# A change to a kernel

A Trainium2 kernel in raw Bass for eight cores. Each change is traced through the code before it is run; then its result is given, and at the end why.

## The inputs

From the reference program:

~~~python
kernel_name = 'mk_adaln_d1_jaxref_1024_bcaef6'
def setup_inputs(seed: int = 0):
    np.random.seed(seed)
    _w = jnp.asarray
    def _L0_attn_setup():
        import jax, jax.numpy as jnp
        import numpy as np
        B, S, H = (8, 1024, 1024)
        HEADS = 8
        HD = H // HEADS
        LAMBDA_INIT = 0.8
        LN_EPS = 1e-05
        key = jax.random.key(seed)
        ks = jax.random.split(key, 16)
        xavier = float(np.sqrt(6.0 / (H + H)))
        inp = {'hidden_states': jax.random.normal(ks[0], (B, S, H), dtype=jnp.float32), 'Wq': jax.random.uniform(ks[1], (H, H), jnp.float32, -xavier, xavier), 'bq': jnp.zeros((H,), jnp.float32), 'Wk': jax.random.uniform(ks[2], (H, H), jnp.float32, -xavier, xavier), 'bk': jnp.zeros((H,), jnp.float32), 'Wv': jax.random.uniform(ks[3], (H, H), jnp.float32, -xavier, xavier), 'bv': jnp.zeros((H,), jnp.float32), 'Wo': jax.random.uniform(ks[4], (H, H), jnp.float32, -xavier, xavier), 'bo': jnp.zeros((H,), jnp.float32), 'lambda_q1': 0.02 * jax.random.normal(ks[5], (HD,), jnp.float32), 'lambda_k1': 0.02 * jax.random.normal(ks[6], (HD,), jnp.float32), 'lambda_q2': 0.02 * jax.random.normal(ks[7], (HD,), jnp.float32), 'lambda_k2': 0.02 * jax.random.normal(ks[8], (HD,), jnp.float32), 'ln_w': jnp.ones((H,), jnp.float32), 'ln_b': jnp.zeros((H,), jnp.float32)}
        return inp
    _L0_attn_in = _L0_attn_setup()
    def _L0_ffn_setup():
        import jax, jax.numpy as jnp
        import numpy as np
        N_EMBD = 1024
        N_STATE = 4096
        key = jax.random.key(seed)
        k_x, k_w1, k_b1, k_w2, k_b2 = jax.random.split(key, 5)
        x = jax.random.normal(k_x, (4, 2048, N_EMBD), dtype=jnp.float32)
        w1 = jax.random.normal(k_w1, (N_EMBD, N_STATE), dtype=jnp.float32) * (1.0 / np.sqrt(N_EMBD))
        b1 = jax.random.normal(k_b1, (N_STATE,), dtype=jnp.float32) * 0.02
        w2 = jax.random.normal(k_w2, (N_STATE, N_EMBD), dtype=jnp.float32) * (1.0 / np.sqrt(N_STATE))
        b2 = jax.random.normal(k_b2, (N_EMBD,), dtype=jnp.float32) * 0.02
        return {'x': x, 'w1': w1, 'b1': b1, 'w2': w2, 'b2': b2}
    _L0_ffn_in = _L0_ffn_setup()
    _L0_c = _w((lambda *s: np.random.randn(*s).astype(np.float32) * 0.05)(8, 1024))
    _L0_wmod = _w((lambda *s: np.random.randn(*s).astype(np.float32) * 0.05)(1024, 6 * 1024) * (1024 ** -0.5))
    _d = {
        "L0_attn_hidden_states": _L0_attn_in["hidden_states"],
        "L0_attn_Wq": _L0_attn_in["Wq"],
        "L0_attn_bq": _L0_attn_in["bq"],
        "L0_attn_Wk": _L0_attn_in["Wk"],
        "L0_attn_bk": _L0_attn_in["bk"],
        "L0_attn_Wv": _L0_attn_in["Wv"],
        "L0_attn_bv": _L0_attn_in["bv"],
        "L0_attn_Wo": _L0_attn_in["Wo"],
        "L0_attn_bo": _L0_attn_in["bo"],
        "L0_attn_lambda_q1": _L0_attn_in["lambda_q1"],
        "L0_attn_lambda_k1": _L0_attn_in["lambda_k1"],
        "L0_attn_lambda_q2": _L0_attn_in["lambda_q2"],
        "L0_attn_lambda_k2": _L0_attn_in["lambda_k2"],
        "L0_attn_ln_w": _L0_attn_in["ln_w"],
        "L0_attn_ln_b": _L0_attn_in["ln_b"],
        "L0_ffn_w1": _L0_ffn_in["w1"],
        "L0_ffn_b1": _L0_ffn_in["b1"],
        "L0_ffn_w2": _L0_ffn_in["w2"],
        "L0_ffn_b2": _L0_ffn_in["b2"],
        "L0_c": _L0_c,
        "L0_wmod": _L0_wmod,
    }
    _x0 = _d["L0_attn_hidden_states"]
    _d["L0_attn_hidden_states"] = jax.random.normal(jax.random.fold_in(jax.random.key(seed), 1), (8, 4096, 1024), dtype=_x0.dtype)
    del _x0
    return _d
~~~

## The kernel

This version passes the check below. Parts that the changes do not touch are left out, as marked.

~~~python
import itertools
import numpy as np
from contextlib import ExitStack
import concourse.bass as bass
import concourse.mybir as mybir
from concourse.bass_utils import run_bass_kernel_spmd
F32 = mybir.dt.float32
BF16 = mybir.dt.bfloat16
AF = mybir.ActivationFunctionType
ALU = mybir.AluOpType
AXX = mybir.AxisListType.X
B, S, H, HEADS, HD, FF = 8, 4096, 1024, 8, 128, 4096
NT = S // 128
KT = H // 128
MT = FF // 128
CW = 512
NC = S // CW
QCW = 1024
NQC = S // QCW
NSEG = HEADS * NQC
NG = NSEG * NT
EPS = 1e-5
ISQ = float(1.0 / np.sqrt(HD))
LAMBDA_INIT = 0.8
OUT_SCALE = 1.0 - LAMBDA_INIT
NEG_HALF_LN_HD = float(-0.5 * np.log(HD))
R0 = 16512
RV = R0 + 65536
RW = RV + 33024
SL = [RW + 32768, RW + 49152, RW + 65536]
EX = SL[2] + 16384
AO = EX + 6144
SQ = AO + 4096
STG = SQ + 2048
CN = STG + 16384
C_C, C_BQ, C_BK, C_LNW, C_LNB, C_B1, C_L = 0, 8, 16, 24, 32, 40, 72
ORDER = [(h, qc) for h in range(6) for qc in range(NQC)]
ORDER += [(h, qc) for qc in range(NQC) for h in (6, 7)]
AVJ = [(0, 0), (0, 129), (0, 258), (1, 0), (1, 129), (1, 258), (2, 0), (2, 129)]
LAG = 3
class Waits:
    def __init__(self, engine):
        self.engine = engine
        self.passed = {}
    def wait_ge(self, sem, value):
        if self.passed.get(sem.name, 0) < value:
            self.engine.wait_ge(sem, value)
            self.passed[sem.name] = value
def use(atoms, after, before=()):
    return list(before), list(atoms), list(after)
def proj_use(h, c, w, after):
    return use([[("proj", h, c, w, kt)] for kt in range(KT)], [("proj_out", h, c, w)] + after)
def proj_uses(h, between):
    for c in range(NC):
        yield proj_use(h, c, 0, [] if c else [("square", h, c, 0)])
        if c:
            yield use([[("norm", h, c - 1)]], [("norm_out", h, c - 1), ("square", h, c, 0)])
        yield proj_use(h, c, 1, [("square", h, c, 1)])
        yield from between.get(c, ())
    yield use([[("norm", h, NC - 1)]], [("norm_out", h, NC - 1), ("bound_a", h)])
def bound_uses(h):
    yield use([[("bound_t", h)]], [("bound_t_out", h)])
    yield use([[("bound_b", h)]], [])
def mod2_use(j):
    load = [("mod2_load", j + 1)] if j < 7 else []
    atoms = [[("mod2", j, i, kt) for i in (i2, i2 + 1) for kt in range(KT)] for i2 in (0, 2)]
    return use(atoms, load + [("mod2_out", j)])
def head_uses(h):
    between = {1: [mod2_use(2 * h)], 5: [mod2_use(2 * h + 1)]} if h < 4 else {}
    if h >= 1:
        between[0] = bound_uses(h + 1)
    yield from proj_uses(h + 2, between)
def fold_uses():
    for ch in range(2):
        for i in range(2):
            yield use([[("wo_fold", ch, i, kt)] for kt in range(KT)],
                      [("wo_fold_out", ch, i, 0)] + [("later", ("wo_fold_out", ch, 1, n)) for n in range(1, KT)
                                             if i])
def tile_uses(t):
    def more(n, *steps):
        return list(steps) if t + n < NT else []
    def back(n, *steps):
        return list(steps) if t >= n else []
# ... lines 84 to 91 left out
FOLD_IT = 24 * NT + 14
TILE_IT = 26 * NT + 13
AT = {0: [("mod2_load", 0)], 24 * NT: [("wo_load",)],
# ... lines 95 to 103 left out
    def __init__(self, steps):
        self.steps, self.todo = steps, []
        self.atoms = self.after = None
        self.pause, self.credit, self.end = 0, 0.0, 0
    def give(self, uses, end):
        self.todo += uses
        self.end = end
    def left(self):
        return sum(len(a) for _, a, _ in self.todo) + len(self.atoms or ())
    def begin(self):
        before, self.atoms, self.after = self.todo.pop(0)
        self.atoms = list(self.atoms)
        self.steps.extend(before)
    def atom(self):
        self.steps.extend(self.atoms.pop(0))
        if not self.atoms:
            self.steps.extend(self.after)
            self.atoms = None
            self.pause = 2
# ... lines 123 to 141 left out
    def rest(self):
        while self.todo or self.atoms:
            if self.atoms is None:
                self.begin()
            self.atom()
        self.pause = 0
# ... lines 148 to 150 left out
    tiles = list(range(NT))
# ... lines 152 to 187 left out
        for _, atoms, after in tile_uses(t):
# ... lines 189 to 197 left out
USE_OF = {"proj": 4, "norm": 3, "bound_t": 2, "bound_b": 2, "mod2": 2, "wo_fold": 3, "wo": 3}
# ... lines 199 to 210 left out
        bank = next(cycle)
# ... lines 212 to 216 left out
def build_nc():
    nc = bass.Bass("TRN2", target_bir_lowering=False)
    def din(name, shape):
        return nc.dram_tensor(name, shape, F32, kind="ExternalInput").ap()
# ... lines 221 to 229 left out
    out_d = nc.dram_tensor("out", [S, H], F32, kind="ExternalOutput").ap()
    ao_scr = nc.dram_tensor("ao_scr", [S, H], BF16, kind="Internal").ap()
    x1_scr = nc.dram_tensor("x1_scr", [S, H], F32, kind="Internal").ap()
    g_scr = nc.dram_tensor("g_scr", [2, H], F32, kind="Internal").ap()
    h2_scr = nc.dram_tensor("h2_scr", [S, H], BF16, kind="Internal").ap()
    w2b = nc.dram_tensor("w2b", [FF, H], BF16, kind="Internal").ap()
    root = ExitStack()
    def at(name, n, dt, off, parts=128):
        return nc.alloc_sbuf_tensor_at(name, [parts, n], dt, offset=off)
# ... lines 239 to 259 left out
    sqA = [at("sqA%d" % i, CW, BF16, AO + 2048 + 1024 * i) for i in range(4)]
# ... lines 261 to 281 left out
    def const(name, n, dt):
        size = -(-n * (2 if dt == BF16 else 4) // 32) * 32
        t = at(name, n, dt, cn_off[0])
        cn_off[0] += size
        return t
    ident_b = const("ident_b", 128, BF16)
    p2m7 = const("p2m7", 128, F32)
# ... lines 289 to 297 left out
    nhl_c = const("nhl_c", 1, F32)
# ... lines 299 to 301 left out
    nk2 = [const("nk2_%d" % i, 2, BF16) for i in range(2)]
    bnd = [const("bnd%d" % i, 4, F32) for i in range(2)]
    bst = const("bst", 8 * 6, F32)
    mvA = [const("mvA%d" % i, 8, F32) for i in range(2)]
    rsA = [const("rsA%d" % i, 4, F32) for i in range(2)]
    nmA = [const("nmA%d" % i, 4, F32) for i in range(2)]
# ... lines 308 to 313 left out
    sc = [root.enter_context(nc.psum_tensor("sc%d" % i, [128, 1024], F32)) for i in range(2)]
    bk = [root.enter_context(nc.psum_tensor("bk%d" % i, [128, 512], F32)) for i in range(4)]
    def bank(i):
        if i < 4:
            return sc[i // 2][:, (i % 2) * 512:(i % 2 + 1) * 512]
        return bk[i - 4][:, :]
    def bank_bf(i):
        return bank(i).bitcast(BF16)
    def sem(name):
        return root.enter_context(nc.semaphore(name))
# ... lines 324 to 327 left out
    d_wv = [sem("d_wv%d" % i) for i in range(4)]
# ... lines 329 to 339 left out
    d_hf = [sem("d_hf%d" % i) for i in range(2)]
    d_xf = [sem("d_xf%d" % i) for i in range(4)]
    d_so = [sem("d_so%d" % i) for i in range(4)]
    s_const = sem("const")
    s_ident = sem("ident")
    p_start, v_start, a_start = sem("p_start"), sem("v_start"), sem("a_start")
    v_bn, v_mv, a_ln, a_rs, g_nm = (sem(n) for n in ("v_bn", "v_mv", "a_ln", "a_rs", "g_nm"))
    v_h, a_h = sem("v_h"), sem("a_h")
    p_T, v_hT, a_hT = sem("p_T"), sem("v_hT"), sem("a_hT")
    p_qk1, a_qk1, g_sq1, p_nm1 = (sem(n) for n in ("p_qk1", "a_qk1", "g_sq1", "p_nm1"))
    v_nk, p_bt = sem("v_nk"), sem("p_bt")
    v_wvc, p_v, v_v, g_ones = sem("v_wvc"), sem("p_v"), sem("v_v"), sem("g_ones")
    v_b0, v_b1, a_b2, p_b3, a_b4, v_b5 = (sem("bnd%d" % i) for i in range(6))
    p_sc, a_exp, p_av01, p_av, v_rec, v_av = (
        sem(n) for n in ("p_sc", "a_exp", "p_av01", "p_av", "v_rec", "v_av"))
    p_use, v_use, a_use = sem("p_use"), sem("v_use"), sem("a_use")
    v_sq, v_tg, v_gate, v_lnr, v_gab, v_ga = (
        sem(n) for n in ("v_sq", "v_tg", "v_gate", "v_lnr", "v_gab", "v_ga"))
# ... lines 358 to 362 left out
        sem(n) for n in ("v_hm", "g_gbb", "g_xb", "p_u", "a_u", "p_y", "v_y", "v_f"))
# ... lines 364 to 366 left out
    def done_pe(key):
        return uses[key][0] + 1
    def emptied(key):
        return use_sem[uses[key][2]], uses[key][3]
    last_proj = ("proj", 7, NC - 1, 1)
    def wait_x1(e, t):
        e.wait_ge(*emptied(("wo", t, 1)))
    def wait_hT(e, c, kt):
        if kt < 2:
            e.wait_ge(v_hT, c + 1)
        else:
            e.wait_ge(a_hT, 3 * c + kt // 2)
    def wait_h(e, t):
        c, i = t // 4, t % 4
        if i < 2:
            e.wait_ge(v_h, 2 * c + i + 1)
        else:
            e.wait_ge(a_h, 2 * c + i - 1)
    def wait_kq(e, h, what, c):
        if h < 2:
            e.wait_ge(a_qk1, 4 * c + 2 * h + what + 1)
        else:
            s, n = emptied(("proj", h, c, what))
            e.wait_ge(s, n)
    def wait_use(e, key):
        e.wait_ge(p_use, done_pe(key))
    def wait_bank(e, key):
        before = uses[key][4]
        b = uses[key][1]
        if before is not None:
            s, n = emptied(before)
            e.wait_ge(s, n)
        elif b == 7:
            e.wait_ge(a_b4, 2)
        else:
            e.wait_ge(a_exp, NG)
    wvv = wv_st[:, :].rearrange("p (k n) -> p k n", k=KT)
    Wvd = Wv_d[:, :].rearrange("(k p) n -> p k n", p=128)
    wm1v = wm1[:, :].rearrange("p (k n) -> p k n", k=KT)
    Wkqd = [d[:, :].rearrange("(k p) n -> p k n", p=128) for d in (Wk_d, Wq_d)]
    def seg_of(g):
        return ORDER[g // NT]
    def av_out(m, b):
        n = 3 if b < 2 else 2
        return n, bk[b][:, 0:129 * n].rearrange("p (j c) -> p j c", c=129)
    def tensor_program(tensor):
        pe = Waits(tensor)
        def mm(out, lhsT, rhs, start, stop):
            return tensor.matmul(out, lhsT, rhs, start=start, stop=stop, skip_group_check=True)
        pe.wait_ge(d_vec, 160)
        pe.wait_ge(s_ident, 1)
        mm(bank(7)[:, 0:76], rows[:, :], ident_f[0:76, 0:76], True, True).then_inc(p_start, 1)
        pe.wait_ge(v_start, 2)
        pe.wait_ge(s_const, 2)
        mm(bank(7)[:, 80:82], p2m7[:, :], lam4[:, 0:2], True, True).then_inc(p_start, 1)
        def transposes(c):
            pe.wait_ge(v_h, 2 * c + 2)
            pe.wait_ge(a_h, 2 * c + 2)
            for kp in range(4):
                b = kp
                if c and kp == 0:
                    pe.wait_ge(v_hT, c)
                elif c:
                    pe.wait_ge(a_hT, 3 * (c - 1) + kp)
                if b in (2, 3) and c > LAG + 1:
                    pe.wait_ge(v_v, 4 * (c - LAG - 1))
                for k2 in range(2):
                    kt = 2 * kp + k2
                    for i in range(4):
                        ins = tensor.transpose(
                            bank_bf(b)[:, k2 * 512 + i * 128:k2 * 512 + (i + 1) * 128],
                            h_bf[i][:, kt * 128:(kt + 1) * 128], ident_b[:, :])
                ins.then_inc(p_T, 1)
        def norms(c):
            for h in range(2):
                for w in range(2):
                    n = 4 * c + 2 * h + w
                    pe.wait_ge(g_sq1, n + 1)
                    if c == 0:
                        pe.wait_ge(v_start, 6)
                    for i in range(4):
                        col = NT * w + 4 * c + i
                        ins = mm(bank(6 + h)[:, col:col + 1], sqA[2 * h + w][:, i * 128:(i + 1) * 128],
                                 ones64[:, 0:1], True, True)
                    ins.then_inc(p_nm1, 1)
        def bound_t(h, b):
            return mm(bank(b)[0:2, 128:256], nk2[h % 2][:, 0:2], ident_b[:, :], True, True)
        def bound_b(h, b):
            return mm(bank(b)[:, 256:257], p2m7[0:2, :], bnd[h % 2][0:2, 2:3], True, True)
        def qk_first(c, h):
            for w in range(2):
                n = 4 * c + 2 * h + w
                b = 4 + w
                if n >= 2:
                    pe.wait_ge(a_qk1, n - 1)
                pe.wait_ge(d_wa, 32)
                for kt in range(KT):
                    wait_hT(pe, c, kt)
                    i = mm(bank(b), W01[w][:, kt * 256 + h * 128:kt * 256 + (h + 1) * 128],
                           hT[:, kt * S + c * CW:kt * S + (c + 1) * CW], kt == 0, kt == KT - 1)
                i.then_inc(p_qk1, 1)
        def v_proj(c):
            pe.wait_ge(v_wvc, KT)
            for i in range(4):
                t = 4 * c + i
                b = 2 + i % 2
                ct = min(c + LAG + 1, NC - 1)
                pe.wait_ge(a_hT, 3 * ct + b)
                if t >= 2:
                    pe.wait_ge(v_v, t - 1)
                for kt in range(KT):
                    ins = mm(bank(b), hT[:, kt * S + t * 128:kt * S + (t + 1) * 128],
                             Wvc[:, kt * CW:(kt + 1) * CW], kt == 0, kt == KT - 1)
                ins.then_inc(p_v, 1)
        pe.wait_ge(a_start, 1)
        transposes(0)
        for j in range(16):
            pe.wait_ge(d_wm[j // 4], 16)
            for kt in range(KT):
                i = mm(bank(6)[:, j:j + 1], wm1[:, kt * 2048 + j * 128:kt * 2048 + (j + 1) * 128],
                       silu_T[:, kt:kt + 1], kt == 0, kt == KT - 1)
        i.then_inc(p_start, 1)
        for c in range(NC):
            qk_first(c, 0)
            if c >= 1:
                norms(c - 1)
            if c + 1 < NC:
                transposes(c + 1)
            qk_first(c, 1)
            if c >= LAG:
                v_proj(c - LAG)
        norms(NC - 1)
        v_proj(NC - LAG)
        for h in range(2):
            pe.wait_ge(v_nk, h + 1)
            bound_t(h, 6 + h).then_inc(p_bt, 1)
        v_proj(NC - LAG + 1)
        for h in range(2):
            pe.wait_ge(a_b2, h + 1)
            bound_b(h, 6 + h).then_inc(p_b3, 1)
        for c in range(NC - LAG + 2, NC):
            v_proj(c)
        def av_bank(g, b):
            h, qc = seg_of(g)
            kt = g % NT
            for j in range(3 * b, min(3 * b + 3, 8)):
                off = AVJ[j][1]
                i = mm(bk[b][:, off:off + 129], expT[g % 4][:, j * 128:(j + 1) * 128],
                       v_aug[:, kt * 516 + (h % 4) * 129:kt * 516 + (h % 4 + 1) * 129],
                       kt == 0 and off == 0, kt == NT - 1)
            if b == 2:
                i.then_inc(p_av, 1)
            elif kt == NT - 1:
                i.then_inc(p_av01, 1)
# ... lines 521 to 550 left out
        for step in steps:
# ... lines 552 to 590 left out
            elif kind == "proj":
# ... lines 592 to 597 left out
                if kt == KT - 1:
                    i.then_inc(p_use, 1)
            elif kind == "norm":
                _, h, c = step
                wait_bank(pe, step)
                for w in range(2):
                    pe.wait_ge(v_sq, 2 * NC * (h - 2) + 2 * c + w + 1)
                    for i in range(4):
                        ins = mm(bank(7)[:, 4 * w + i:4 * w + i + 1],
                                 sqF[w][:, i * 128:(i + 1) * 128], ones64[:, 0:1], True, True)
                ins.then_inc(p_use, 1)
            elif kind == "bound_t":
                h = step[1]
                wait_bank(pe, step)
                pe.wait_ge(v_nk, h + 1)
                bound_t(h, 7).then_inc(p_use, 1)
            elif kind == "bound_b":
                h = step[1]
                wait_bank(pe, step)
                pe.wait_ge(a_b2, h + 1)
                bound_b(h, 7).then_inc(p_use, 1)
            elif kind == "mod2":
                _, j, i, kt = step
                if kt == 0 and i == 0:
                    wait_bank(pe, step[:2])
                    pe.wait_ge(d_wms, 16 * (j + 1))
                ins = mm(bank(7)[:, i:i + 1], wms[:, kt * 512 + i * 128:kt * 512 + (i + 1) * 128],
                         silu_T[:, kt:kt + 1], kt == 0, kt == KT - 1)
                if (i, kt) == (3, KT - 1):
                    ins.then_inc(p_use, 1)
            elif kind == "wo_fold":
                _, ch, i, kt = step
# ... lines 630 to 636 left out
                if kt == KT - 1:
                    ins.then_inc(p_use, 1)
            elif kind == "wo":
                _, t, ch, kt = step
# ... lines 641 to 659 left out
    def scalar_program(scalar):
        sa = Waits(scalar)
        def act(out, in_, fn, bias=0.0, scale=1.0):
            return scalar.activation(out, in_, fn, bias=bias, scale=scale)
        scalar.dma_start(bvbc[:, :], bv_d[:].partition_broadcast(128)).then_inc(d_bv, 16)
        sa.wait_ge(v_start, 1)
        act(silu_T[:, :], vecT[:, C_C:C_C + 8], AF.Silu).then_inc(a_start, 1)
        sa.wait_ge(p_start, 2)
        act(lam4[:, 2:4], bank(7)[:, 80:82], AF.Exp, scale=128.0).then_inc(a_start, 1)
        def rstd(c):
            mvv = mvA[c % 2][:, :].rearrange("p (i s) -> p i s", s=2)
            sa.wait_ge(v_mv, 4 * c + 4)
            sa.wait_ge(s_const, 2)
            act(rsA[c % 2][:, :], mvv[:, :, 1], AF.Ln, bias=eps_c[:, 0:1]).then_inc(a_ln, 1)
            sa.wait_ge(a_ln, c + 1)
            act(rsA[c % 2][:, :], rsA[c % 2][:, :], AF.Exp, scale=-0.5).then_inc(a_rs, 1)
        def norm(c):
            sa.wait_ge(g_nm, 2 * c + 2)
            if c:
                sa.wait_ge(p_T, 4 * c)
            for i in (2, 3):
                act(h_bf[i][:, :], xr[(4 * c + i) % 8][:, :], AF.Identity,
                    bias=nmA[c % 2][:, i:i + 1], scale=rsA[c % 2][:, i:i + 1]).then_inc(a_h, 1)
        def hT_out(c):
            for kp in range(1, 4):
                b = kp
                sa.wait_ge(p_T, 4 * c + kp + 1)
                sa.wait_ge(v_start, 6)
                for k2 in range(2):
                    kt = 2 * kp + k2
                    i = act(hT[:, kt * S + c * CW:kt * S + (c + 1) * CW],
                            bank_bf(b)[:, k2 * 512:(k2 + 1) * 512], AF.Identity,
                            bias=saT[:, kt:kt + 1], scale=caT[:, kt:kt + 1])
                i.then_inc(a_hT, 1)
        def qk_out(c, h):
            for w, (dst, col) in enumerate(((kS[h], C_BK), (qS[h], C_BQ))):
                sa.wait_ge(p_qk1, 4 * c + 2 * h + w + 1)
                act(dst[:, c * CW:(c + 1) * CW], bank(4 + w), AF.Identity,
                    bias=vecT[:, col + h:col + h + 1]).then_inc(a_qk1, 1)
        rstd(0)
        norm(0)
        hT_out(0)
        rstd(1)
        norm(1)
        for c in range(NC):
            qk_out(c, 0)
            if c + 1 < NC:
                hT_out(c + 1)
            qk_out(c, 1)
            if c + 2 < NC:
                rstd(c + 2)
                norm(c + 2)
        def bound_ln(h):
            sa.wait_ge(v_b1, h + 1)
            act(bnd[h % 2][0:2, 2:3], bnd[h % 2][0:2, 1:2], AF.Ln).then_inc(a_b2, 1)
        def bound_exp(h, b):
            return act(bnd[h % 2][:, 3:4], bank(b)[:, 256:257], AF.Exp, bias=nhl_c[:, 0:1], scale=64.0)
        for h in range(2):
            bound_ln(h)
        for h in range(2):
            sa.wait_ge(p_b3, h + 1)
            bound_exp(h, 6 + h).then_inc(a_b4, 1)
        def gelu(b, mt):
            n = MT * b + mt
            sa.wait_ge(p_u, n + 1)
            act(g_sb[mt][:, :], bank(n % 3), AF.Gelu,
                bias=vecT[:, C_B1 + mt:C_B1 + mt + 1]).then_inc(a_u, 1)
        for step in steps:
            kind = step[0]
            if kind == "qk":
                g = step[1]
                h, qc = seg_of(g)
                sa.wait_ge(p_sc, g + 1)
                sa.wait_ge(v_b5, h + 1)
                if g >= 4:
                    sa.wait_ge(p_av, g - 3)
                act(expT[g % 4][:, :], sc[g % 2][:, :], AF.Exp, bias=Bneg[:, h:h + 1],
                    scale=ISQ).then_inc(a_exp, 1)
            elif kind == "bound_t_out":
                bound_ln(step[1])
            elif kind == "bound_b":
                wait_use(sa, step)
                bound_exp(step[1], 7).then_inc(a_use, 1)
            elif kind == "up":
                gelu(step[1], step[2])
        for b in range(1, NC):
            for mt in range(MT):
                gelu(b, mt)
    def vector_program(vector):
        ve = Waits(vector)
        def tt(out, a, b, op):
            return vector.tensor_tensor(out, a, b, op)
        def ts(out, a, s1, s2, op0, op1=None):
            if op1 is None:
                return vector.tensor_scalar(out, a, s1, None, op0)
            return vector.tensor_scalar(out, a, s1, s2, op0, op1)
        def stt(out, a, s, b, op0, op1):
            return vector.scalar_tensor_tensor(out, a, s, b, op0, op1)
        ve.wait_ge(s_const, 1)
        ts(ident_f[:, :], iota_t[:, :], 0.0, None, ALU.is_equal)
        ts(ident_b[:, :], iota_t[:, :], 0.0, None, ALU.is_equal).then_inc(s_ident, 1)
        ve.wait_ge(p_start, 1)
        vector.tensor_copy(vecT[:, :], bank(7)[:, 0:76]).then_inc(v_start, 1)
        lv = vecT[:, C_L:C_L + 4].rearrange("p (a b) -> p a b", b=2)
        ve.wait_ge(v_start, 1)
        tt(lam4[:, 0:2], lv[:, :, 0], lv[:, :, 1], ALU.mult).then_inc(v_start, 1)
        ve.wait_ge(a_start, 2)
        tt(lam4[:, 4:5], lam4[:, 2:3], lam4[:, 3:4], ALU.subtract).then_inc(v_start, 1)
        ve.wait_ge(v_start, 3)
        ts(lamneg[:, :], lam4[:, 4:5], LAMBDA_INIT, -1.0, ALU.add, ALU.mult).then_inc(v_start, 1)
        ve.wait_ge(v_start, 4)
        ve.wait_ge(d_bv, 16)
        stt(bveff[:, :], bvbc[:, CW:H], lamneg[:, 0:1], bvbc[:, 0:CW], ALU.mult,
            ALU.add).then_inc(v_start, 1)
        def stats(c, tiles):
            for i in tiles:
                t = 4 * c + i
                x = xr[t % 8]
                ve.wait_ge(d_x[t % 8], 16 * (t // 8 + 1))
                vector.bn_stats(bst[:, 12 * i:12 * i + 6], x[:, 0:512])
                vector.bn_stats(bst[:, 12 * i + 6:12 * i + 12], x[:, 512:1024]).then_inc(v_bn, 1)
                ve.wait_ge(v_bn, t + 1)
                vector.bn_aggr(mvA[c % 2][:, 2 * i:2 * i + 2],
                               bst[:, 12 * i:12 * i + 12]).then_inc(v_mv, 1)
        def norm(c):
            ve.wait_ge(a_rs, c + 1)
            if c:
                ve.wait_ge(p_T, 4 * c)
            for i in range(2):
                ts(h_bf[i][:, :], xr[(4 * c + i) % 8][:, :], mvA[c % 2][:, 2 * i:2 * i + 1],
                   rsA[c % 2][:, i:i + 1], ALU.subtract, ALU.mult).then_inc(v_h, 1)
        def hT_out(c):
            ve.wait_ge(p_T, 4 * c + 1)
            ve.wait_ge(v_start, 6)
            for kt in range(2):
                i = ts(hT[:, kt * S + c * CW:kt * S + (c + 1) * CW],
                       bank_bf(0)[:, kt * 512:(kt + 1) * 512], caT[:, kt:kt + 1],
                       saT[:, kt:kt + 1], ALU.mult, ALU.add)
            i.then_inc(v_hT, 1)
        def wv_combine(q):
            ve.wait_ge(d_wv[q], 16)
            ve.wait_ge(v_start, 4)
            for kt in (2 * q, 2 * q + 1):
                stt(Wvc[:, kt * CW:(kt + 1) * CW], wvv[:, kt, CW:H], lamneg[:, 0:1],
                    wvv[:, kt, 0:CW], ALU.mult, ALU.add).then_inc(v_wvc, 1)
        def v_out(c, tiles=range(4)):
            ve.wait_ge(v_start, 5)
            for i in tiles:
                t = 4 * c + i
                ve.wait_ge(p_v, t + 1)
                tt(v_aug[:, t * 516:(t + 1) * 516].rearrange("p (j c) -> p j c", j=4)[:, :, 0:128],
                   bank(2 + i % 2).rearrange("p (j c) -> p j c", j=4),
                   bveff[:, :].rearrange("p (j c) -> p j c", j=4), ALU.add).then_inc(v_v, 1)
        def part_max(h, norms):
            vector.reduce_max(nk2[h % 2][:, 0:2], norms.rearrange("p (w n) -> p w n", w=2),
                              axis=AXX).then_inc(v_nk, 1)
        def bound_max(h, b):
            return vector.reduce_max(bnd[h % 2][0:2, 0:1], bank(b)[0:2, 128:256], axis=AXX)
        def bound_clamp(h):
            r = h % 2
            ts(bnd[r][0:2, 1:2], bnd[r][0:2, 0:1], 1e-30, None, ALU.max).then_inc(v_b1, 1)
        stats(0, range(4))
        norm(0)
        ve.wait_ge(p_start, 3)
        vector.tensor_copy(saT[:, :], bank(6)[:, 0:8])
        ts(caT[:, :], bank(6)[:, 8:16], 1.0, None, ALU.add).then_inc(v_start, 1)
        hT_out(0)
        stats(1, range(4))
        norm(1)
        for c in range(NC):
            if c + 2 < NC:
                stats(c + 2, range(2))
            if c + 1 < NC:
                hT_out(c + 1)
            if c + 2 < NC:
                stats(c + 2, range(2, 4))
            if c == LAG:
                wv_combine(2)
                wv_combine(3)
            if c >= LAG:
                v_out(c - LAG, range(2))
            if c + 2 < NC:
                norm(c + 2)
            if c >= LAG:
                v_out(c - LAG, range(2, 4))
            if c == LAG - 1:
                wv_combine(0)
                wv_combine(1)
        ve.wait_ge(p_nm1, 4 * NC)
        for h in range(2):
            part_max(h, bank(6 + h)[:, 0:2 * NT])
        v_out(NC - LAG)
        for h in range(2):
            ve.wait_ge(p_bt, h + 1)
            bound_max(h, 6 + h).then_inc(v_b0, 1)
            ve.wait_ge(v_b0, h + 1)
            bound_clamp(h)
        v_out(NC - LAG + 1)
        for h in range(2):
            ve.wait_ge(a_b4, h + 1)
            ts(Bneg[:, h:h + 1], bnd[h][:, 3:4], -1.0, None, ALU.mult).then_inc(v_b5, 1)
        for c in range(NC - LAG + 2, NC):
            v_out(c)
        def row_stats(o, src, mv, s_bn, s_mv, n):
            vector.bn_stats(bst[:, o:o + 6], src[:, 0:512])
            vector.bn_stats(bst[:, o + 6:o + 12], src[:, 512:1024]).then_inc(s_bn, 1)
            ve.wait_ge(s_bn, n)
            vector.bn_aggr(mv[:, :], bst[:, o:o + 12]).then_inc(s_mv, 1)
        def modulate(b):
            ve.wait_ge(d_hf[b % 2], 16 * (b // 2 + 1))
            for kt in range(KT):
                v = h2F[b % 2][:, kt * CW:(kt + 1) * CW]
                i = ts(v, v, cbT[:, kt:kt + 1], sbT[:, kt:kt + 1], ALU.mult, ALU.add)
            i.then_inc(v_hm, 1)
        n_gab = 0
        for step in steps:
# ... lines 876 to 901 left out
            elif kind == "square":
# ... lines 903 to 906 left out
                if (h, c) != (2, 0):
                    wait_use(ve, ("norm", h, c - 1) if c else ("norm", h - 1, NC - 1))
                tt(sqF[w][:, :], dst[:, cs], dst[:, cs], ALU.mult).then_inc(v_sq, 1)
            elif kind == "norm_out":
                _, h, c = step
                wait_use(ve, ("norm", h, c))
                vector.tensor_copy(
                    nall[h % 2][:, :].rearrange("p (w n) -> p w n", w=2)[:, :, 4 * c:4 * c + 4],
                    bank(7)[:, 0:8].rearrange("p (w i) -> p w i", w=2)).then_inc(v_use, 1)
            elif kind == "bound_a":
                h = step[1]
                ve.wait_ge(*emptied(("norm", h, NC - 1)))
                part_max(h, nall[h % 2][:, :])
            elif kind == "bound_t_out":
                h = step[1]
                wait_use(ve, ("bound_t", h))
                bound_max(h, 7).then_inc(v_use, 1)
                ve.wait_ge(*emptied(("bound_t", h)))
                bound_clamp(h)
            elif kind == "bound_b":
                h = step[1]
                ve.wait_ge(*emptied(step))
                ts(Bneg[:, h:h + 1], bnd[h % 2][:, 3:4], -1.0, None, ALU.mult).then_inc(v_b5, 1)
            elif kind == "mod2_out":
                j = step[1]
                wait_use(ve, ("mod2", j))
                if j < 2:
                    vector.tensor_copy(sbT[:, 4 * j:4 * j + 4], bank(7)[:, 0:4]).then_inc(v_use, 1)
                elif j < 4:
                    ts(cbT[:, 4 * j - 8:4 * j - 4], bank(7)[:, 0:4], 1.0, None,
                       ALU.add).then_inc(v_use, 1)
                else:
                    if j > 4:
                        ve.wait_ge(d_g[(j - 1) % 2], 16 * ((j - 1) // 2 - 1))
                    ts(tg[0][:, :], bank(7)[:, 0:4], 0.0, 2.0, ALU.is_ge, ALU.mult)
                    vector.tensor_copy(tg[1][:, :], bank(7)[:, 0:4]).then_inc(v_use, 1)
                    ve.wait_ge(*emptied(("mod2", j)))
                    stt(tg[1][:, :], tg[1][:, :], -1.0, tg[1][:, :], ALU.mult,
# ... lines 945 to 1011 left out
        for t in range(NT):
            if t % 4 == 0 and 4 <= t < NT - 4:
                modulate(t // 4 + 1)
            for ch in range(2):
                n = 2 * t + ch
                cs = slice(ch * 512, (ch + 1) * 512)
                ve.wait_ge(p_y, n + 1)
                tt(yt[ch][:, :], bank(3 + n % 4), gb_b[:, cs], ALU.mult).then_inc(v_y, 1)
                ve.wait_ge(v_y, n + 1)
                ve.wait_ge(g_xb, t + 1)
                tt(x1f[t % 4][:, cs], x1f[t % 4][:, cs], yt[ch][:, :], ALU.add).then_inc(v_f, 1)
    def gpsimd_program(gpsimd):
        po = Waits(gpsimd)
        gpsimd.iota(iota_t[:, :], pattern=[[-1, 128]], base=0, channel_multiplier=1,
                    allow_small_or_imprecise_dtypes=True).then_inc(s_const, 1)
        gpsimd.memset(p2m7[:, :], 2.0 ** -7)
        gpsimd.memset(ones64[:, :], 1.0)
        gpsimd.memset(eps_c[:, :], EPS)
        gpsimd.memset(nh_c[:, :], -0.5)
        gpsimd.memset(nhl_c[:, :], NEG_HALF_LN_HD).then_inc(s_const, 1)
        for j in range(4):
            if j == 3:
                for i in range(2):
                    gpsimd.dma_start(W01[i][:, :].rearrange("p (k n) -> p k n", k=KT),
                                     Wkqd[i][:, :, 0:256]).then_inc(d_wa, 16)
            gpsimd.dma_start(wm1v[:, :, j * 512:(j + 1) * 512],
                             wmod_d[:, j * 512:(j + 1) * 512].rearrange("(k p) n -> p k n", p=128)
                             ).then_inc(d_wm[j], 16)
        def rstd(c):
            mvv = mvA[c % 2][:, :].rearrange("p (i s) -> p i s", s=2)
            po.wait_ge(a_rs, c + 1)
            gpsimd.tensor_tensor(nmA[c % 2][:, :], mvv[:, :, 0], rsA[c % 2][:, :],
                                 ALU.mult).then_inc(g_nm, 1)
            po.wait_ge(g_nm, 2 * c + 1)
            gpsimd.tensor_scalar(nmA[c % 2][:, :], nmA[c % 2][:, :], -1.0, None,
                                 ALU.mult).then_inc(g_nm, 1)
        def squares(c, h):
            for w, dst in enumerate((kS[h], qS[h])):
                n = 4 * c + 2 * h + w
                src = dst[:, c * CW:(c + 1) * CW]
                po.wait_ge(a_qk1, n + 1)
                if c:
                    po.wait_ge(p_nm1, n - 3)
                gpsimd.tensor_tensor(sqA[2 * h + w][:, :], src, src, ALU.mult).then_inc(g_sq1, 1)
        rstd(0)
        rstd(1)
        for c in range(NC):
            squares(c, 0)
            squares(c, 1)
            if c + 2 < NC:
                rstd(c + 2)
        po.wait_ge(v_wvc, KT)
        gpsimd.memset(v_aug[:, :].rearrange("p (t c) -> p t c", c=129)[:, :, 128:129],
                      1.0).then_inc(g_ones, 1)
        po.wait_ge(v_h, 2 * NC)
        po.wait_ge(a_h, 2 * NC)
        for i in range(2):
            gpsimd.dma_start(Wre[i][:, :].rearrange("p (k n) -> p k n", k=KT),
                             Wkqd[i][:, :, 256:H]).then_inc(d_wb, 16)
        n_rt = 0
        for step in steps:
            kind = step[0]
            if kind == "mod2_load":
                j = step[1]
                col = (3 * H, 4 * H, 2 * H, 5 * H)[j // 2] + (j % 2) * 512
                if j:
                    wait_use(po, ("mod2", j - 1))
                else:
                    po.wait_ge(p_T, 4 * NC)
                gpsimd.dma_start(wms[:, :].rearrange("p (k n) -> p k n", k=KT),
                                 wmod_d[:, col:col + 512].rearrange("(k p) n -> p k n", p=128)
# ... lines 1083 to 1136 left out
        for t in range(NT):
            po.wait_ge(d_xf[t % 4], 16 * (t // 4 + 1))
            gpsimd.tensor_tensor(x1f[t % 4][:, :], x1f[t % 4][:, :], gbb2[:, :],
                                 ALU.add).then_inc(g_xb, 1)
    def sync_program(sync):
        sp = Waits(sync)
        for off, n, d in ((C_C, 8, c_d), (C_BQ, 8, bq_d), (C_BK, 8, bk_d), (C_LNW, 8, lnw_d),
                          (C_LNB, 8, lnb_d), (C_B1, 32, b1_d)):
            sync.dma_start(rows[off:off + n, :], d[:].rearrange("(k p) -> k p", p=128)).then_inc(d_vec, 16)
        for i, d in enumerate((lq1_d, lk1_d, lq2_d, lk2_d)):
            sync.dma_start(rows[C_L + i:C_L + i + 1, :], d[None, :]).then_inc(d_vec, 16)
        def x_first(c):
            for i in range(4):
                t = 4 * c + i
                if t >= 8:
                    wait_h(sp, t - 8)
                if c:
                    sp.wait_ge(d_wm[3], 16)
                sync.dma_start(xr[t % 8][:, :], x_d[t * 128:(t + 1) * 128, :]).then_inc(d_x[t % 8], 16)
        x_first(0)
        x_first(1)
        for c in range(2, NC):
            x_first(c)
            if c in (4, 5):
                for q in (2 * c - 8, 2 * c - 7):
                    sync.dma_start(wvv[:, 2 * q:2 * q + 2, :],
                                   Wvd[:, 2 * q:2 * q + 2, :]).then_inc(d_wv[q], 16)
        def h2_load(b):
            for t in range(4 * b, 4 * b + 4):
                sp.wait_ge(d_h2[t % 3], 16 * (t // 3 + 1))
            if b >= 2:
                sp.wait_ge(p_u, MT * (b - 1))
            elif b == 1:
                sp.wait_ge(p_av, NG)
                for m in (NSEG - 2, NSEG - 1):
                    sp.wait_ge(d_ao[m % 2], 16 * (m // 2 + 1))
            else:
                sp.wait_ge(p_sc, 24 * NT)
            sync.dma_start_transpose(h2F[b % 2][:, :].rearrange("p (k n) -> p k n", k=KT),
                                     h2_scr[b * CW:(b + 1) * CW, :]).then_inc(d_hf[b % 2], 16)
        for step in steps:
# ... lines 1178 to 1255 left out
        def x1_load(t):
            if t >= 4:
                sp.wait_ge(d_so[t % 4], 16 * (t // 4))
            sync.dma_start(x1f[t % 4][:, :], x1_scr[t * 128:(t + 1) * 128, :]).then_inc(d_xf[t % 4], 16)
# ... lines 1260 to 1282 left out
_NC_CACHE = None
def kernel(**inputs):
    global _NC_CACHE
    if _NC_CACHE is None:
        _NC_CACHE = build_nc()
# ... lines 1288 to 1325 left out
~~~

## The check

Each version is built for the chip and then run in the instruction-level simulator with its race detector on. The run must end, and the outputs must be finite and agree with the reference within bounds. A version can fail by a data race, a semaphore race, a deadlock, NaN or inf, wrong values, a read of memory that it has not written, or a refusal by the build. The simulator fills memory that was never written with NaN and refuses most reads of bytes that still belong to an earlier tile. The race detector takes semaphore waits and drains, with what follows from them, as order. Queue order serves between TensorE's matmuls and transposes, except in the row-tile case below; on another engine it does not order a compute instruction's write after an earlier compute instruction's read, whatever the distance. It also counts as data races, when nothing orders them, two engines on one PSUM bank and 32-partition quadrant, reads included; two matmuls from different row tiles of one tiling mode into one bank and quadrant; and two Pool instructions in which different Q7 cores both read or both write the same 16 partitions, the cores being counted from each operand's start partition. A wait on an engine's compute instruction covers its earlier compute instructions. Most reads of SBUF or PSUM bytes last written under another tensor's name are refused, padding included.

## Change 1, to the kernel above

~~~diff
--- before.py
+++ after.py
@@ -37,7 +37,8 @@
 ORDER = [(h, qc) for h in range(6) for qc in range(NQC)]
 ORDER += [(h, qc) for qc in range(NQC) for h in (6, 7)]
 AVJ = [(0, 0), (0, 129), (0, 258), (1, 0), (1, 129), (1, 258), (2, 0), (2, 129)]
-LAG = 3
+TB = (0, 1, 2, 0)
+VB = (3, 6)
 class Waits:
     def __init__(self, engine):
         self.engine = engine
@@ -343,7 +344,7 @@
     s_const = sem("const")
     s_ident = sem("ident")
     p_start, v_start, a_start = sem("p_start"), sem("v_start"), sem("a_start")
-    v_bn, v_mv, a_ln, a_rs, g_nm = (sem(n) for n in ("v_bn", "v_mv", "a_ln", "a_rs", "g_nm"))
+    v_bn, v_mv, a_ln, a_rs, v_nm = (sem(n) for n in ("v_bn", "v_mv", "a_ln", "a_rs", "v_nm"))
     v_h, a_h = sem("v_h"), sem("a_h")
     p_T, v_hT, a_hT = sem("p_T"), sem("v_hT"), sem("a_hT")
     p_qk1, a_qk1, g_sq1, p_nm1 = (sem(n) for n in ("p_qk1", "a_qk1", "g_sq1", "p_nm1"))
@@ -423,13 +424,12 @@
             pe.wait_ge(v_h, 2 * c + 2)
             pe.wait_ge(a_h, 2 * c + 2)
             for kp in range(4):
-                b = kp
+                b = TB[kp] if c else kp
                 if c and kp == 0:
+                    pe.wait_ge(a_hT, 3 * c)
                     pe.wait_ge(v_hT, c)
-                elif c:
-                    pe.wait_ge(a_hT, 3 * (c - 1) + kp)
-                if b in (2, 3) and c > LAG + 1:
-                    pe.wait_ge(v_v, 4 * (c - LAG - 1))
+                elif c and kp == 3:
+                    pe.wait_ge(v_hT, c + 1)
                 for k2 in range(2):
                     kt = 2 * kp + k2
                     for i in range(4):
@@ -445,14 +445,14 @@
                     if c == 0:
                         pe.wait_ge(v_start, 6)
                     for i in range(4):
-                        col = NT * w + 4 * c + i
-                        ins = mm(bank(6 + h)[:, col:col + 1], sqA[2 * h + w][:, i * 128:(i + 1) * 128],
+                        col = 2 * NT * h + NT * w + 4 * c + i
+                        ins = mm(bank(7)[:, col:col + 1], sqA[2 * h + w][:, i * 128:(i + 1) * 128],
                                  ones64[:, 0:1], True, True)
                     ins.then_inc(p_nm1, 1)
-        def bound_t(h, b):
-            return mm(bank(b)[0:2, 128:256], nk2[h % 2][:, 0:2], ident_b[:, :], True, True)
-        def bound_b(h, b):
-            return mm(bank(b)[:, 256:257], p2m7[0:2, :], bnd[h % 2][0:2, 2:3], True, True)
+        def bound_t(h, off=128):
+            return mm(bank(7)[0:2, off:off + 128], nk2[h % 2][:, 0:2], ident_b[:, :], True, True)
+        def bound_b(h, off=128):
+            return mm(bank(7)[:, off + 128:off + 129], p2m7[0:2, :], bnd[h % 2][0:2, 2:3], True, True)
         def qk_first(c, h):
             for w in range(2):
                 n = 4 * c + 2 * h + w
@@ -465,15 +465,15 @@
                     i = mm(bank(b), W01[w][:, kt * 256 + h * 128:kt * 256 + (h + 1) * 128],
                            hT[:, kt * S + c * CW:kt * S + (c + 1) * CW], kt == 0, kt == KT - 1)
                 i.then_inc(p_qk1, 1)
-        def v_proj(c):
+        def v_proj(c, tiles=range(4)):
             pe.wait_ge(v_wvc, KT)
-            for i in range(4):
+            for i in tiles:
                 t = 4 * c + i
-                b = 2 + i % 2
-                ct = min(c + LAG + 1, NC - 1)
-                pe.wait_ge(a_hT, 3 * ct + b)
+                b = VB[i % 2]
                 if t >= 2:
                     pe.wait_ge(v_v, t - 1)
+                else:
+                    pe.wait_ge(v_start, 6)
                 for kt in range(KT):
                     ins = mm(bank(b), hT[:, kt * S + t * 128:kt * S + (t + 1) * 128],
                              Wvc[:, kt * CW:(kt + 1) * CW], kt == 0, kt == KT - 1)
@@ -488,24 +488,33 @@
         i.then_inc(p_start, 1)
         for c in range(NC):
             qk_first(c, 0)
-            if c >= 1:
-                norms(c - 1)
-            if c + 1 < NC:
+            qk_first(c, 1)
+            if c == 0:
+                transposes(1)
+                continue
+            norms(c - 1)
+            if c == 1:
+                v_proj(0)
+            if c < NC - 2:
+                v_proj(c, (0, 1))
                 transposes(c + 1)
-            qk_first(c, 1)
-            if c >= LAG:
-                v_proj(c - LAG)
+                v_proj(c, (2, 3))
+            elif c == NC - 2:
+                v_proj(c, (0,))
+                transposes(c + 1)
+                v_proj(c, (1,))
+        v_proj(NC - 2, (2, 3))
+        v_proj(NC - 1, (0,))
         norms(NC - 1)
-        v_proj(NC - LAG)
+        v_proj(NC - 1, (1,))
         for h in range(2):
             pe.wait_ge(v_nk, h + 1)
-            bound_t(h, 6 + h).then_inc(p_bt, 1)
-        v_proj(NC - LAG + 1)
+            bound_t(h, 128 + 129 * h).then_inc(p_bt, 1)
+        v_proj(NC - 1, (2,))
         for h in range(2):
             pe.wait_ge(a_b2, h + 1)
-            bound_b(h, 6 + h).then_inc(p_b3, 1)
-        for c in range(NC - LAG + 2, NC):
-            v_proj(c)
+            bound_b(h, 128 + 129 * h).then_inc(p_b3, 1)
+        v_proj(NC - 1, (3,))
         def av_bank(g, b):
             h, qc = seg_of(g)
             kt = g % NT
@@ -610,12 +619,12 @@
                 h = step[1]
                 wait_bank(pe, step)
                 pe.wait_ge(v_nk, h + 1)
-                bound_t(h, 7).then_inc(p_use, 1)
+                bound_t(h).then_inc(p_use, 1)
             elif kind == "bound_b":
                 h = step[1]
                 wait_bank(pe, step)
                 pe.wait_ge(a_b2, h + 1)
-                bound_b(h, 7).then_inc(p_use, 1)
+                bound_b(h).then_inc(p_use, 1)
             elif kind == "mod2":
                 _, j, i, kt = step
                 if kt == 0 and i == 0:
@@ -674,7 +683,7 @@
             sa.wait_ge(a_ln, c + 1)
             act(rsA[c % 2][:, :], rsA[c % 2][:, :], AF.Exp, scale=-0.5).then_inc(a_rs, 1)
         def norm(c):
-            sa.wait_ge(g_nm, 2 * c + 2)
+            sa.wait_ge(v_nm, c + 1)
             if c:
                 sa.wait_ge(p_T, 4 * c)
             for i in (2, 3):
@@ -682,7 +691,7 @@
                     bias=nmA[c % 2][:, i:i + 1], scale=rsA[c % 2][:, i:i + 1]).then_inc(a_h, 1)
         def hT_out(c):
             for kp in range(1, 4):
-                b = kp
+                b = TB[kp] if c else kp
                 sa.wait_ge(p_T, 4 * c + kp + 1)
                 sa.wait_ge(v_start, 6)
                 for k2 in range(2):
@@ -696,29 +705,23 @@
                 sa.wait_ge(p_qk1, 4 * c + 2 * h + w + 1)
                 act(dst[:, c * CW:(c + 1) * CW], bank(4 + w), AF.Identity,
                     bias=vecT[:, col + h:col + h + 1]).then_inc(a_qk1, 1)
-        rstd(0)
-        norm(0)
-        hT_out(0)
-        rstd(1)
-        norm(1)
         for c in range(NC):
+            rstd(c)
+            norm(c)
+            hT_out(c)
             qk_out(c, 0)
-            if c + 1 < NC:
-                hT_out(c + 1)
             qk_out(c, 1)
-            if c + 2 < NC:
-                rstd(c + 2)
-                norm(c + 2)
         def bound_ln(h):
             sa.wait_ge(v_b1, h + 1)
             act(bnd[h % 2][0:2, 2:3], bnd[h % 2][0:2, 1:2], AF.Ln).then_inc(a_b2, 1)
-        def bound_exp(h, b):
-            return act(bnd[h % 2][:, 3:4], bank(b)[:, 256:257], AF.Exp, bias=nhl_c[:, 0:1], scale=64.0)
+        def bound_exp(h, off=128):
+            return act(bnd[h % 2][:, 3:4], bank(7)[:, off + 128:off + 129], AF.Exp, bias=nhl_c[:, 0:1],
+                       scale=64.0)
         for h in range(2):
             bound_ln(h)
         for h in range(2):
             sa.wait_ge(p_b3, h + 1)
-            bound_exp(h, 6 + h).then_inc(a_b4, 1)
+            bound_exp(h, 128 + 129 * h).then_inc(a_b4, 1)
         def gelu(b, mt):
             n = MT * b + mt
             sa.wait_ge(p_u, n + 1)
@@ -739,7 +742,7 @@
                 bound_ln(step[1])
             elif kind == "bound_b":
                 wait_use(sa, step)
-                bound_exp(step[1], 7).then_inc(a_use, 1)
+                bound_exp(step[1]).then_inc(a_use, 1)
             elif kind == "up":
                 gelu(step[1], step[2])
         for b in range(1, NC):
@@ -781,8 +784,13 @@
                 ve.wait_ge(v_bn, t + 1)
                 vector.bn_aggr(mvA[c % 2][:, 2 * i:2 * i + 2],
                                bst[:, 12 * i:12 * i + 12]).then_inc(v_mv, 1)
+        def shift(c):
+            mvv = mvA[c % 2][:, :].rearrange("p (i s) -> p i s", s=2)
+            ve.wait_ge(a_rs, c + 1)
+            stt(nmA[c % 2][:, :], mvv[:, :, 0], -1.0, rsA[c % 2][:, :], ALU.mult,
+                ALU.mult).then_inc(v_nm, 1)
         def norm(c):
-            ve.wait_ge(a_rs, c + 1)
+            shift(c)
             if c:
                 ve.wait_ge(p_T, 4 * c)
             for i in range(2):
@@ -808,13 +816,13 @@
                 t = 4 * c + i
                 ve.wait_ge(p_v, t + 1)
                 tt(v_aug[:, t * 516:(t + 1) * 516].rearrange("p (j c) -> p j c", j=4)[:, :, 0:128],
-                   bank(2 + i % 2).rearrange("p (j c) -> p j c", j=4),
+                   bank(VB[i % 2]).rearrange("p (j c) -> p j c", j=4),
                    bveff[:, :].rearrange("p (j c) -> p j c", j=4), ALU.add).then_inc(v_v, 1)
         def part_max(h, norms):
             vector.reduce_max(nk2[h % 2][:, 0:2], norms.rearrange("p (w n) -> p w n", w=2),
                               axis=AXX).then_inc(v_nk, 1)
-        def bound_max(h, b):
-            return vector.reduce_max(bnd[h % 2][0:2, 0:1], bank(b)[0:2, 128:256], axis=AXX)
+        def bound_max(h, off=128):
+            return vector.reduce_max(bnd[h % 2][0:2, 0:1], bank(7)[0:2, off:off + 128], axis=AXX)
         def bound_clamp(h):
             r = h % 2
             ts(bnd[r][0:2, 1:2], bnd[r][0:2, 0:1], 1e-30, None, ALU.max).then_inc(v_b1, 1)
@@ -826,40 +834,42 @@
         hT_out(0)
         stats(1, range(4))
         norm(1)
-        for c in range(NC):
-            if c + 2 < NC:
-                stats(c + 2, range(2))
-            if c + 1 < NC:
-                hT_out(c + 1)
-            if c + 2 < NC:
-                stats(c + 2, range(2, 4))
-            if c == LAG:
-                wv_combine(2)
-                wv_combine(3)
-            if c >= LAG:
-                v_out(c - LAG, range(2))
-            if c + 2 < NC:
-                norm(c + 2)
-            if c >= LAG:
-                v_out(c - LAG, range(2, 4))
-            if c == LAG - 1:
-                wv_combine(0)
-                wv_combine(1)
+        hT_out(1)
+        for q in range(4):
+            wv_combine(q)
+        for i in range(4):
+            v_out(0, (i,))
+            stats(2, (i,))
+        norm(2)
+        v_out(1, (0, 1))
+        hT_out(2)
+        v_out(1, (2, 3))
+        for c in range(2, NC - 2):
+            stats(c + 1, range(4))
+            norm(c + 1)
+            v_out(c, (0, 1))
+            hT_out(c + 1)
+            v_out(c, (2, 3))
+        stats(NC - 1, range(4))
+        norm(NC - 1)
+        v_out(NC - 2, (0,))
+        hT_out(NC - 1)
+        v_out(NC - 2, (1, 2, 3))
+        v_out(NC - 1, (0,))
         ve.wait_ge(p_nm1, 4 * NC)
         for h in range(2):
-            part_max(h, bank(6 + h)[:, 0:2 * NT])
-        v_out(NC - LAG)
+            part_max(h, bank(7)[:, 2 * NT * h:2 * NT * (h + 1)])
+        v_out(NC - 1, (1,))
         for h in range(2):
             ve.wait_ge(p_bt, h + 1)
-            bound_max(h, 6 + h).then_inc(v_b0, 1)
+            bound_max(h, 128 + 129 * h).then_inc(v_b0, 1)
             ve.wait_ge(v_b0, h + 1)
             bound_clamp(h)
-        v_out(NC - LAG + 1)
+        v_out(NC - 1, (2,))
         for h in range(2):
             ve.wait_ge(a_b4, h + 1)
             ts(Bneg[:, h:h + 1], bnd[h][:, 3:4], -1.0, None, ALU.mult).then_inc(v_b5, 1)
-        for c in range(NC - LAG + 2, NC):
-            v_out(c)
+        v_out(NC - 1, (3,))
         def row_stats(o, src, mv, s_bn, s_mv, n):
             vector.bn_stats(bst[:, o:o + 6], src[:, 0:512])
             vector.bn_stats(bst[:, o + 6:o + 12], src[:, 512:1024]).then_inc(s_bn, 1)
@@ -920,7 +930,7 @@
             elif kind == "bound_t_out":
                 h = step[1]
                 wait_use(ve, ("bound_t", h))
-                bound_max(h, 7).then_inc(v_use, 1)
+                bound_max(h).then_inc(v_use, 1)
                 ve.wait_ge(*emptied(("bound_t", h)))
                 bound_clamp(h)
             elif kind == "bound_b":
@@ -1037,14 +1047,6 @@
             gpsimd.dma_start(wm1v[:, :, j * 512:(j + 1) * 512],
                              wmod_d[:, j * 512:(j + 1) * 512].rearrange("(k p) n -> p k n", p=128)
                              ).then_inc(d_wm[j], 16)
-        def rstd(c):
-            mvv = mvA[c % 2][:, :].rearrange("p (i s) -> p i s", s=2)
-            po.wait_ge(a_rs, c + 1)
-            gpsimd.tensor_tensor(nmA[c % 2][:, :], mvv[:, :, 0], rsA[c % 2][:, :],
-                                 ALU.mult).then_inc(g_nm, 1)
-            po.wait_ge(g_nm, 2 * c + 1)
-            gpsimd.tensor_scalar(nmA[c % 2][:, :], nmA[c % 2][:, :], -1.0, None,
-                                 ALU.mult).then_inc(g_nm, 1)
         def squares(c, h):
             for w, dst in enumerate((kS[h], qS[h])):
                 n = 4 * c + 2 * h + w
@@ -1053,13 +1055,9 @@
                 if c:
                     po.wait_ge(p_nm1, n - 3)
                 gpsimd.tensor_tensor(sqA[2 * h + w][:, :], src, src, ALU.mult).then_inc(g_sq1, 1)
-        rstd(0)
-        rstd(1)
         for c in range(NC):
             squares(c, 0)
             squares(c, 1)
-            if c + 2 < NC:
-                rstd(c + 2)
         po.wait_ge(v_wvc, KT)
         gpsimd.memset(v_aug[:, :].rearrange("p (t c) -> p t c", c=129)[:, :, 128:129],
                       1.0).then_inc(g_ones, 1)
@@ -1155,12 +1153,10 @@
                 sync.dma_start(xr[t % 8][:, :], x_d[t * 128:(t + 1) * 128, :]).then_inc(d_x[t % 8], 16)
         x_first(0)
         x_first(1)
+        for q in range(4):
+            sync.dma_start(wvv[:, 2 * q:2 * q + 2, :], Wvd[:, 2 * q:2 * q + 2, :]).then_inc(d_wv[q], 16)
         for c in range(2, NC):
             x_first(c)
-            if c in (4, 5):
-                for q in (2 * c - 8, 2 * c - 7):
-                    sync.dma_start(wvv[:, 2 * q:2 * q + 2, :],
-                                   Wvd[:, 2 * q:2 * q + 2, :]).then_inc(d_wv[q], 16)
         def h2_load(b):
             for t in range(4 * b, 4 * b + 4):
                 sp.wait_ge(d_h2[t % 3], 16 * (t // 3 + 1))
~~~

### Trace

1. The diff, hunk by hunk.
- Constants: `LAG` goes; `TB = (0, 1, 2, 0)` and `VB = (3, 6)` come.
- Semaphore `g_nm` becomes `v_nm`.
- `transposes`: banks 0,1,2,0 for c >= 1, with new waits on `a_hT` and `v_hT`.
- `norms`: all in bank 7, columns `2*NT*h + NT*w + 4c + i`.
- `bound_t`/`bound_b`: bank 7 at `off`.
- `v_proj`: takes a tile list, uses banks 3 and 6, drops the `ct` wait and adds `v_start` 6 for t < 2.
- PE loop reordered.
- Scalar: `norm` waits on `v_nm`, `hT_out` uses TB, per-chunk order is rstd, norm, hT_out, qk_out; `bound_exp` reads bank 7.
- Vector: new `shift` writes `nmA`; `v_out` uses VB; `part_max` and `bound_max` read bank 7; the loop is unrolled by hand.
- Pool: `rstd` removed.
- Sync: the four `wvv` loads move to just after `x_first(1)`.

2. Transposes. Chunk 0 uses banks 0..3, p_T 1..4. Chunk 1, kp=0, waits a_hT 3 and v_hT 1, so banks 0..3 are all emptied. Its kp=3 goes to bank 0 again after `pe.wait_ge(v_hT, c + 1)` = 2, which is the vector's read of kp=0. Chunk 2 kp=0 waits a_hT 6, covering the scalar read of bank 0 (kp=3 of chunk 1). The last trip, c=7, waits a_hT 21, v_hT 7, then v_hT 8. Scalar kp=3 reads `TB[3]` = 0 after p_T 4c+4. The banks agree.

3. `v_proj`. Tile 0 writes bank 3, last read by scalar's chunk 0 kp=3; PE had already waited a_hT 3. Tile 1 writes bank 6, where the modulation columns were; `pe.wait_ge(v_start, 6)` covers both vector reads of it. For t=8, v_v >= 7 means tile 6 in bank 3 has been read; t=31 needs v_v 30, i.e. tile 29 in bank 6. Is hT(c) written when the `ct` wait is gone? `qk_first(c, ...)` ran `wait_hT` for every kt first, so yes.

4. Deadlock, first trips. Scalar does rstd(0), norm(0), hT_out(0), qk_out(0,0), qk_out(0,1), rstd(1). Vector does stats(0), norm(0), hT_out(0), stats(1), then shift(1) on a_rs 2. PE runs both `qk_first(0, ...)` before transposes(1), so scalar reaches rstd(1). Vector's `v_out(0,(0,))` needs p_v 1; PE reaches it after qk(1) and norms(0), with v_wvc 8 produced just before on vector. stats(2) interleaves and `d_x` there depends on chunk 0's v_h and a_h, already met.

5. Deadlock, middle and end. At c=3, PE does qk(3), norms(2), tiles 12 and 13, transposes(4), tiles 14 and 15. Vector does stats(4), norm(4), v_out tiles 12 and 13, hT_out(4), tiles 14 and 15. norm(4) needs a_rs 5, after qk_out(3,1), which PE's qk(3) feeds. At c=6 tile 24 precedes transposes(7) on PE, and on vector tile 24 precedes hT_out(7). Then tiles 25..27, 28, norms(7), 29: vector has v_out to tile 28, then `ve.wait_ge(p_nm1, 4 * NC)` = 32, which norms(7) supplies. No cycle.

6. `shift`. It reads mvA and rsA after a_rs c+1, which itself follows v_mv 4c+4, so its own engine's writes are ordered. `nmA[c % 2]` was last read by scalar norm(c-2); vector's hT_out(c-2) waited a p_T that follows that a_h. Scalar rewrites rsA[c%2] only after v_mv 4c+4, later in the vector queue than norm(c-2). All three `scalar_tensor_tensor` operands are SBUF with start partition 0. No `g_nm` user remains in the printed lines.

7. The `wvv` loads. The tile's offset is in lines left out (239 to 259). Pool's `po.wait_ge(v_wvc, KT)` before the v_aug memset suggests it shares bytes with v_aug, and all combines still precede v_out(0). Whether wm1 also shares those bytes cannot be told: the new loads wait for `d_wm[3]` but not for PE's reads of wm1. This stays open.

8. Bank 7 at start-up. The norms for chunk 0 wait v_start 6, after both the vecT copy and the scalar Exp of columns 80:82. The columns 0..127 do not collide: h=0 takes 0..63, h=1 takes 64..127. bound_t takes 128..255 and 257..384; bound_b takes 256 and 385. Each is within 512.

9. Are those accesses ordered as a whole bank, though? The Trainium skill's PSUM page says a different address in the same bank and quadrant still collides, reads included, and that the guard has to be per bank and quadrant. Vector runs
`for h in range(2): part_max(h, bank(7)[:, 2 * NT * h:2 * NT * (h + 1)])`, with v_nk becoming 1 after h=0 and 2 after h=1. PE runs `pe.wait_ge(v_nk, h + 1)` then `bound_t(h, 128 + 129 * h)`. For h=0 the PE passes at v_nk 1 and writes bank 7, partitions 0 and 1, columns 128:256. At that moment vector's part_max(1) is reading bank 7, all 128 partitions, columns 64:128.

10. Does another wait cover it? Between norms(7) and bound_t(0) PE runs only `v_proj(NC - 1, (1,))`, t=29, waiting v_v 28, an increment of v_out tile 27, earlier in the vector queue than part_max. The wait v_nk 1 covers part_max(0) and what precedes it, not part_max(1). In the other direction part_max(1) waits p_nm1 32 only, which precedes bound_t(0). So the two are unordered in both directions, on quadrant 0 of bank 7. Before the change these were banks 6 and 7 with `6 + h`, so h=0's matmul went to bank 6 while part_max(1) read bank 7.

11. The same pattern repeats. Vector's bound_max(0) reads bank 7 partitions 0:2 after p_bt 1, while PE's bound_t(1) needs only v_nk 2 and writes the same bank and quadrant. Scalar's bound_exp(0) reads column 256 after p_b3 1, while bound_b(1) waits only a_b2 2 and writes column 385. In the later "bound" steps each one is a separate bank 7 use with `wait_bank`, and the sites keep offset 128, so those are not altered.

12. Remaining places. Lines 552 to 590 are left out, so the waits of the first attention writes to banks 3 and 6 after v_proj cannot be read. They are not needed for the finding.

13. Weighing. The missing order between bound_t(0) and part_max(1) is certain in the semaphore graph, and two further pairs follow it. The wvv load is only a possible extra race of the same kind. Nothing found stops the run earlier, and values would otherwise stay right, since columns are disjoint. The forecast is a data race reported as a PSUM bank 7 conflict between TensorE and VectorE.

Verdict before the run: it fails with a data race (chance of passing: 6 in 100).

### Result

The version failed with a data race.

~~~text
PsumBankConflict: PSUM bank conflict (core 0): PE WRITE(bk3) and the earlier DVE READ(bk3) both use PSUM bank 7, partitions 0-31, and nothing orders them: the earlier instruction is DVE instruction #184 and engine PE is only synchronized with DVE instructions through #183.
Prior Instruction I-24894 : DVE TensorReduce out=[dt.bfloat16@nk2_1_174_set:[[2, 128], [1, 2]]] in=[dt.float32@bk3_set+64:[[512, 128], [32, 2], [1, 32]]] op=AluOpType.max axis=AxisListType.X  update:S[v_nk]++1
Current Instruction I-2593 :  PE Matmult out=[dt.float32@bk3_set+128:[[512, 2], [1, 128]]] in=[dt.bfloat16@ident_b_154_set:[[128, 128], [1, 128]], dt.bfloat16@nk2_0_173_set:[[2, 128], [1, 2]]] start_tensor_calc=True stop_tensor_calc=True tile_size=(128, 32) tile_position=(0, 0)  update:S[p_bt]++1
~~~

## Trying a fix

Steps 9 to 11 found this: DVE #184 is part_max(1), PE's v_nk wait covers through #183, and bound_t(0) writes bank 7. One more pair is bound_b(0) against bound_max(1). Each phase must finish both heads before another engine enters the bank.

~~~diff
--- before.py
+++ after.py
@@ -509,9 +509,9 @@
         v_proj(NC - 1, (1,))
         for h in range(2):
-            pe.wait_ge(v_nk, h + 1)
+            pe.wait_ge(v_nk, 2)
             bound_t(h, 128 + 129 * h).then_inc(p_bt, 1)
         v_proj(NC - 1, (2,))
         for h in range(2):
-            pe.wait_ge(a_b2, h + 1)
+            pe.wait_ge(a_b2, 2)
             bound_b(h, 128 + 129 * h).then_inc(p_b3, 1)
         v_proj(NC - 1, (3,))
@@ -721,5 +721,5 @@
             bound_ln(h)
         for h in range(2):
-            sa.wait_ge(p_b3, h + 1)
+            sa.wait_ge(p_b3, 2)
             bound_exp(h, 128 + 129 * h).then_inc(a_b4, 1)
         def gelu(b, mt):
@@ -862,5 +862,5 @@
         v_out(NC - 1, (1,))
         for h in range(2):
-            ve.wait_ge(p_bt, h + 1)
+            ve.wait_ge(p_bt, 2)
             bound_max(h, 128 + 129 * h).then_inc(v_b0, 1)
             ve.wait_ge(v_b0, h + 1)
~~~

Each wait now asks for 2, which the previous phase supplies without needing the waiting engine, so bank 7 passes whole from DVE to PE, DVE, PE and ACT with no cycle. Tiles 30 and 31 need only v_v 29 and 30, both produced in time. The remaining risk is the first attention use of banks 3 and 6, whose waits stand in left-out lines; sc[1] likely waits for all of v_v already. Chance of passing: 84 in 100.

The patched version passed the check.

The run confirms that the four waits for 2 order all four pairs; none was tested alone, and the patched version was not run on a chip. They cure the fault, giving up the overlap of one head's step with the other head's next step. "Each phase must finish both heads" is too strong: the bank could also be passed head by head, head 0 through all its phases before head 1 begins, and separate banks, as before the change, also work. "sc[1] likely waits for all of v_v" guesses at left-out lines.

## Why change 1 failed

The deciding rule is in the check's text and on the Trainium skill's PSUM page: two engines conflict on one bank and 32-partition quadrant whatever the address, reads included. Before the change `bound_t(h, 6 + h)` and its sibling calls kept head 0 in bank 6 and head 1 in bank 7. A chip would be harmed where the accesses overlap: the same page measures a collision error and wrong data in the reader.

The trace in hindsight. The forecast of the trace was right. Steps 9 and 10 decided it.

Step 13 is false in "two further pairs follow it": there are three. Step 11 names two; the third is `bound_b(0)`, which waits a_b2 1 and so follows v_b1 1, while `bound_max(1)` may still be reading bank 7. The patched wait `pe.wait_ge(a_b2, 2)` orders it.

Steps 7 and 12 left doubts resting on left-out lines: the bytes of wv_st, and the first attention writes to banks 3 and 6. The patched version keeps both and passes, so the check finds nothing there; that settles nothing for a chip.

To carry over. When per-head work in separate PSUM banks is merged into one bank, check each pair of accesses by two different engines to that bank and quadrant, across heads as well as within one: waits must order the pair one way or the other, even where the columns are disjoint.
